# A change to a kernel

A Trainium2 kernel in raw Bass. Each change is traced through the code before it is run; then its result is given, and at the end why.

## The inputs

The reference program's inputs, by name, type and shape:

~~~text
x: float32 [2500, 256]
src: int32 [40000]
dst: int32 [40000]
edge_type_8: int32 [40000]
L0_gnn_W1: float32 [8, 256, 256]
L0_gnn_self_w1: float32 [256, 256]
L0_gnn_b1: float32 [256]
L0_gnn_W2: float32 [8, 256, 256]
L0_gnn_self_w2: float32 [256, 256]
L0_gnn_b2: float32 [256]
L0_ffn_gate_w: float32 [256, 8]
L0_ffn_gate_b: float32 [8]
L0_ffn_w1: float32 [8, 256, 1024]
L0_ffn_b1: float32 [8, 1024]
L0_ffn_w2: float32 [8, 1024, 256]
L0_ffn_b2: float32 [8, 256]
~~~

## The kernel

This version passes the check below. Parts that the changes do not touch are left out, as marked.

~~~python
from contextlib import ExitStack
import numpy as np
import concourse.bass as bass
from concourse import mybir
F32 = mybir.dt.float32
R32 = mybir.dt.float32r
I32 = mybir.dt.int32
U32 = mybir.dt.uint32
ALU = mybir.AluOpType
ACT = mybir.ActivationFunctionType
AX = mybir.AxisListType
N, D, R, E = 2500, 256, 8, 40000
P = 125
NK = N // P
H = D // 128
ROW = 2 * D + 2
TERMS = R + 1
CHUNKS = E // P
GROUP_CHUNKS = 16
GROUPS = CHUNKS // GROUP_CHUNKS
WIN = 16
KEYS = R * WIN
GROUP_WIN = 152
WINDOW_PASSES = -(-N // WIN)
NPAD = ((WINDOW_PASSES - 1) * WIN + GROUP_WIN + 127) // 128 * 128
EDGE_TILE, EDGE_TILES = 80, 4
RING = 16
HOTS = 8
OFFSETS = 8
SUMS = 4
STAGE = 8
STAGES = GROUP_CHUNKS // STAGE
SPAN = GROUP_WIN * R * H
POOL_ROWS = (3, 11, 19)
SUMMED_CREDIT = RING + 1
ADDED_CREDIT = SUMMED_CREDIT + 1
W_STEPS = R * H * H
SELF_BLOCKS = 5
SELF_COLS = N // SELF_BLOCKS
EPS = 1e-5
EXPERTS, FF = 8, 1024
FT = FF // 128
CAP = -(-5 * N // (4 * EXPERTS))
SLOT_TILE, SLOT_TILES = 98, 4
SLOTS = SLOT_TILE * SLOT_TILES
# ... lines 46 to 48 left out
GNN_AT = B2_AT + EXPERTS * H
BIASES = GNN_AT + 2 * H
NO_ROW = 8192
FLT_MAX = 3.4028234663852886e38
NAN_INF_TO = 10000.0
def w_steps_after(u):
    first, slots = 1, GROUP_CHUNKS - 3
    done = lambda v: min(W_STEPS, max(0, (v - first) * W_STEPS // slots))
    return range(done(u), done(u + 1))
def build(nc, io, out):
    with ExitStack() as ctx:
        def sb(name, shape, dt=F32):
            return ctx.enter_context(nc.sbuf_tensor(name, shape, dt))
        def sem(name):
            return ctx.enter_context(nc.semaphore(name))
        table = [nc.dram_tensor(f"table{l}", (N, D), F32, kind="Internal").ap() for l in range(2)]
        disp = nc.dram_tensor("dispatched", (EXPERTS * SLOTS, ROW), F32, kind="Internal").ap()
        rows = sb("rows", [P, NK, ROW])
        f_rows, x_rows = rows[:, :, 0:D], rows[:, :, D:2 * D]
# ... lines 68 to 79 left out
        stage = sb("stage", [P, STAGES, STAGE], U32)
        ident = sb("ident", [128, 128])
        tri = sb("tri", [P, P])
        ones = sb("ones", [1, 128])
        empty_rows = sb("empty_rows", [128, 2, ROW])
        zeros = empty_rows[:, 0, 0:2 * D]
        key_iota_i = sb("key_iota_i", [P, KEYS], I32)
# ... lines 87 to 89 left out
        bias_rows = sb("bias_rows", [BIASES, 128])
        bias_cols = sb("bias_cols", [128, BIASES])
        stats = sb("stats", [P, NK, 6])
        ln = sb("ln", [P, 8, NK])
        gate_w = sb("gate_w", [128, H, EXPERTS])
        gate_b = sb("gate_b", [P, EXPERTS])
        lg = sb("lg", [P, 4, NK, EXPERTS])
        picked = sb("picked", [P, EXPERTS, NK])
        counts = sb("counts", [P, EXPERTS, NK])
        tok = sb("tok", [P, 12, NK])
# ... lines 100 to 106 left out
        def in_turn(stack, name, shape, dt=F32):
            return stack.enter_context(nc.sbuf_tensor(name, shape, dt))
# ... lines 109 to 126 left out
        with nc.sbuf_tensor("mid_full", [128, FT, SLOTS], F32) as mid_full:
            pass
        mid_lo = sb("mid_lo", [128, FT, SLOTS], R32)
        def first_weights(w):
            return w[:, 0:2048].rearrange("p (h f) -> p h f", h=H)
        def second_weights(w):
            return w[:, 2048:4096].rearrange("p (t d) -> p t d", t=FT)
        bank = [ctx.enter_context(nc.psum_tensor(f"bank{i}", [128, 512], F32)) for i in range(8)]
        chunk_sum = [bank[4 + i][:, 0:H * KEYS].rearrange("p (h k) -> p h k", h=H) for i in range(SUMS)]
        edges_in, gate_in, bias_in = sem("edges_in"), sem("gate_in"), sem("bias_in")
# ... lines 137 to 144 left out
        var_ready, std_ready = sem("var_ready"), sem("std_ready")
        rows_ready = sem("rows_ready")
        rows_ready_p = sem("rows_ready_p")
        norm_ready = sem("norm_ready")
        turned, turned_used = sem("turned"), sem("turned_used")
        passes_ready = sem("passes_ready")
        disp_empty, disp_in, over_out = sem("disp_empty"), sem("disp_in"), sem("over_out")
        L = []
# ... lines 153 to 158 left out
                w_added=s("w_added"), self_done=s("self_done"), self_out=s("self_out"), cols_in=s("cols_in"),
                complete=s("complete"), relu=s("relu"), back=s("back"), back_a=s("back_a"), back_v=s("back_v"),
                claimed=s("claimed")))
        logits_done, scores_ready, exps_ready = sem("logits_done"), sem("scores_ready"), sem("exps_ready")
        totals_ready, before_ready = sem("totals_ready"), sem("before_ready")
        slots_ready = sem("slots_ready")
        pair = lambda name: [sem(f"{name}0"), sem(f"{name}1")]
# ... lines 166 to 172 left out
        def in_register(eng, value):
            return value if isinstance(value, int) else eng.snap(value)
        def passes_of(eng):
            eng.wait_ge(passes_ready, 1)
            return eng.value_load(passes_i[0:1, 0:1], min_val=1, max_val=WINDOW_PASSES)
        def strided_cols(buf, h, k0, nk):
            return buf[:, h, 0:N].rearrange("c (p k) -> c k p", k=NK)[:, k0:k0 + nk, :]
        def rows_normalised(eng, before, k):
            by_pool = sum(row < k for row in POOL_ROWS)
            eng.wait_ge(rows_ready, before * (NK - len(POOL_ROWS)) + k - by_pool)
            if by_pool:
                eng.wait_ge(rows_ready_p, before * len(POOL_ROWS) + by_pool)
        block = ctx.enter_context(nc.Block())
        @block.sync
        def _(sp):
            x_v = io["x"].rearrange("(p k) d -> p k d", k=NK)
            for i in range(4):
                sp.dma_start(x_rows[:, 5 * i:5 * i + 5, :], x_v[:, 5 * i:5 * i + 5, :]).then_inc(x_in[i], 16)
            sp.dma_start(bias_rows[0:B2_AT, :], io["L0_ffn_b1"].rearrange("e (t c) -> (e t) c", c=128))\
              .then_inc(bias_in, 16)
# ... lines 193 to 198 left out
            def load_weights(l, h):
                sp.dma_start(weights[l][:, h, 0:R, :],
                             io[f"L0_gnn_W{l + 1}"][:, h * 128:h * 128 + 128, :].rearrange("r c o -> c r o"))\
                  .then_inc(weights_in[l], 16)
                sp.dma_start(weights[l][:, h, R, :], io[f"L0_gnn_self_w{l + 1}"][h * 128:h * 128 + 128, :])\
                  .then_inc(weights_in[l], 16)
# ... lines 205 to 207 left out
            for i in range(5):
                rows_normalised(sp, 0, 4 * i + 4)
                sp.dma_start(t_v[:, 4 * i:4 * i + 4, :], f_rows[:, 4 * i:4 * i + 4, :]).then_inc(L[0]["table_in"], 16)
            sp.wait_ge(consts, 1)
            for i in range(EXPERTS):
# ... lines 213 to 215 left out
                for j in range(0, SLOT_TILES, 2):
                    sp.wait_ge(L[0]["w_done"], 2 * H + (2 * i + 1 + j // 2) * H)
                    sp.dma_start(disp[i * SLOTS:(i + 1) * SLOTS, :].rearrange("(p j) d -> p j d", j=SLOT_TILES)
                                 [:, j:j + 2, :], empty_rows[0:SLOT_TILE, :, :])\
                      .then_inc(disp_empty, 16)
            sp.dma_start(gate_w[:, :, :], io["L0_ffn_gate_w"].rearrange("(h c) e -> c h e", c=128)).then_inc(gate_in, 16)
            sp.dma_start(gate_b[:, :], io["L0_ffn_gate_b"].rearrange("(a e) -> a e", a=1).to_broadcast([P, EXPERTS]))\
              .then_inc(gate_in, 16)
            t_v = table[1].rearrange("(p k) d -> p k d", k=NK)
            for i in range(5):
                sp.wait_ge(L[0]["back_a"], i + 1)
                sp.wait_ge(L[0]["back_v"], i + 1)
                sp.dma_start(t_v[:, 4 * i:4 * i + 4, :], f_rows[:, 4 * i:4 * i + 4, :]).then_inc(L[1]["table_in"], 16)
            def load_w1(e):
                sp.dma_start(w_raw[:, 0:2048], io["L0_ffn_w1"][bass.ds(e, 1), :, :]
                             .rearrange("a (h c) f -> c (a h) f", c=128)).then_inc(w1_in, 16)
            def load_w2(e):
                sp.dma_start(w_raw[:, 2048:4096], io["L0_ffn_w2"][bass.ds(e, 1), :, :]
                             .rearrange("a (t c) d -> c (a t) d", c=128)).then_inc(w2_in, 16)
            def slot_part(e, first, last):
                return disp[bass.ds(e * SLOTS, SLOTS), first:last].rearrange("(p j) d -> p j d", j=SLOT_TILES)
            def load_ahead(e, v, more=True):
                if more:
                    sp.wait_ge(w1_split, e)
# ... lines 240 to 264 left out
        def _(pool):
# ... lines 266 to 282 left out
            def normalise(nth):
                pool.wait_ge(norm_ready, nth)
                for k in POOL_ROWS:
                    pool.tensor_scalar(f_rows[:, k, :], x_rows[:, k, :], ln[:, 0, k:k + 1], ln[:, 4, k:k + 1],
                                       ALU.subtract, ALU.mult).then_inc(rows_ready_p, 1)
            normalise(1)
            for l in range(2):
                S = L[l]
# ... lines 291 to 304 left out
                            ).then_inc(S["slot"][q], 16)
            normalise(2)
            pool.wait_ge(disp_empty, 2 * EXPERTS * 16)
            pool.wait_ge(slots_ready, 1)
            for k in range(NK):
                pool.indirect_dma_start(
                    disp, bass.IndirectOffsetOnAxis(ap=slot_to[:, k:k + 1], axis=0), rows[:, k, :], None,
                    bounds_check=EXPERTS * SLOTS - 1, oob_is_err=False).then_inc(disp_in, 16)
            for k in range(NK):
                pool.indirect_dma_start(
                    out, bass.IndirectOffsetOnAxis(ap=token_over[:, k:k + 1], axis=0), x_rows[:, k, :], None,
                    bounds_check=N - 1, oob_is_err=False).then_inc(over_out, 16)
            def send(half, v, part=None):
                e = half * 2 + v
                pool.wait_ge(y_result, e + 1 + (part or 0))
                pool.sem_inc(L[1]["claimed"], 1)
                for j in range(SLOT_TILES) if part is None else range(2 * part, 2 * part + 2):
                    pool.indirect_dma_start(
                        out, bass.IndirectOffsetOnAxis(ap=slot_info[v][:, j, 0:1], axis=0), y_out[v][:, j, :], None,
                        bounds_check=N - 1, oob_is_err=False).then_inc(y_sent[v], 16)
            with pool.Fori(0, EXPERTS // 2 - 1) as half:
                for v in range(2):
# ... lines 327 to 334 left out
        def _(act):
# ... lines 336 to 339 left out
            for j in range(3):
                nc.scalar.activation(edges_f[:, j], edges_i[:, j], ACT.Copy).then_inc(edges_as_f, 1)
            act.wait_ge(edges_turned, 3)
            nc.scalar.activation(edges_t[:, 0, 0:CHUNKS], bank[4][:P, 0:CHUNKS], ACT.Copy).then_inc(edges_copied, 1)
            nc.scalar.activation(edges_t[:, 1, 0:CHUNKS], bank[5][:P, 0:CHUNKS], ACT.Copy, scale=float(WIN), bias=1.0)\
                .then_inc(edges_copied, 1)
            nc.scalar.activation(edges_t[:, 2, CHUNKS:], bank[6][:P, 0:GROUP_CHUNKS], ACT.Copy)
            nc.scalar.activation(edges_t[:, 2, 0:CHUNKS], bank[6][:P, 0:CHUNKS], ACT.Copy).then_inc(edges_copied, 1)
            act.drain()
            def stage_indices(l, c, s):
                nc.scalar.activation(stage[:, s, :], edges_t[:, 2, bass.ds(c, STAGE)], ACT.Copy)\
                    .then_inc(L[l]["staged"], 1)
            def clear_accum(l, odd):
                nc.scalar.activation(
                    accum[:, bass.ds(odd * SPAN, SPAN)].rearrange("c (a b) -> c a b", b=GROUP_WIN),
                    zeros[:, None, 0:GROUP_WIN].to_broadcast([128, R * H, GROUP_WIN]), ACT.Copy)\
                    .then_inc(L[l]["zeroed"], 1)
# ... lines 357 to 361 left out
            nc.scalar.activation(bias_cols[:, :], bank[3][:, 0:BIASES], ACT.Copy)\
                .then_inc(bias_copied, 1)
            act.wait_ge(var_ready, 1)
            nc.scalar.activation(ln[:, 3, :], ln[:, 2, :], ACT.Sqrt).then_inc(std_ready, 1)
            def turned_out(first, count, per, dest):
                for i in range(count):
                    act.wait_ge(turned, first + i + 1)
                    nc.scalar.activation(dest(i), bank[4 + (first + i) % 4][:, 0:4 * per]
                                         .rearrange("c (k p) -> c k p", k=4), ACT.Copy).then_inc(turned_used, 1)
            def dest_cols(buf):
                return lambda i: strided_cols(buf, i % H, 4 * (i // H), 4)
            turned_out(0, 5 * H, P, dest_cols(cols[0]))
            for l in range(2):
                S = L[l]
                def stage_ahead(k, g, s):
                    act.wait_ge(S["slot"][(s + 1) * STAGE - 1], k * (GROUPS * 16) + g * 16 + 16)
                    stage_indices(l, g * GROUP_CHUNKS + (GROUP_CHUNKS + s * STAGE), s)
                def ahead(k, g):
                    for s in range(STAGES):
                        stage_ahead(k, g, s)
                    act.wait_ge(S["w_done"], k * (GROUPS * H) + g * H + 2 * H)
                    clear_accum(l, (g + 1) % 2)
                stage_ahead(0, 0, 0)
                act.wait_ge(bias_copied, 1)
                at = GNN_AT + H * l
                for i in range(SELF_BLOCKS * H):
# ... lines 388 to 403 left out
                if l == 0:
# ... lines 405 to 412 left out
                    act.wait_ge(S["back"], NK // 2)
                    nc.scalar.activation(cols[1][:, 1, 0:N], cols[1][:, 1, 0:N], ACT.Relu).then_inc(S["relu"], 1)
            def split_w1(e):
                act.wait_ge(w1_in, e * 16 + 16)
                nc.scalar.activation(w_hi[:, 0:2048], w_raw[:, 0:2048], ACT.Copy).then_inc(w1_hi, 1)
            act.wait_ge(L[1]["complete"], 1)
            split_w1(0)
            act.wait_ge(var_ready, 2)
            nc.scalar.activation(ln[:, 3, :], ln[:, 2, :], ACT.Sqrt).then_inc(std_ready, 1)
            turned_out(5 * H, 5 * H, P, dest_cols(cols[1]))
            act.wait_ge(scores_ready, 1)
            nc.scalar.activation(lg[:, 1], lg[:, 0], ACT.Exp).then_inc(exps_ready, 1)
            def slots_high(e):
                for h in range(H):
                    act.wait_ge(slots_turned, e * H + (h + 1))
                    nc.scalar.activation(slot_hi[:, h, :], bank[4 + h][:, 0:SLOTS], ACT.Copy).then_inc(slots_hi, 1)
            def expert(half, v, first=False, last=False):
                e = half * 2 + v
                for t in range(FT):
                    act.wait_ge(mid_done, e * FT + (t + 1))
                    nc.scalar.activation(mid_full[:, t, :], bank[t % 2][:, 0:SLOTS], ACT.Relu,
                                         bias=bias_cols[:, bass.ds(e * FT + t, 1)]).then_inc(mid_out, 1)
                    if t % 2:
                        if t == 1:
                            act.wait_ge(w2_in, e * 16 + 16)
                        at = 2048 + t // 2 * 512
                        nc.scalar.activation(w_hi[:, at:at + 512], w_raw[:, at:at + 512], ACT.Copy).then_inc(w2_hi, 1)
                if not last:
                    split_w1(e + 1)
                if not first:
                    scale(half - (1 - v), 1 - v)
                if not last:
                    slots_high(e + 1)
                for h in range(H):
                    act.wait_ge(y_done, e * H + (h + 1))
                    nc.scalar.activation(y_cols[:, h, :], bank[6 + h][:, 0:SLOTS], ACT.Identity,
                                         bias=bias_cols[:, bass.ds(B2_AT + e * H + h, 1)]).then_inc(y_cols_in, 1)
            def scale(half, v):
                e = half * 2 + v
                act.wait_ge(info_in[v], half * 16 + 16)
                for j in range(SLOT_TILES):
                    act.wait_ge(y_turned, e * 2 + (j // 2 + 1))
                    nc.scalar.activation(y_raw[v][:, j, :], bank[2 + j // 2][:SLOT_TILE, j % 2 * D:(j % 2 + 1) * D],
                                         ACT.Copy, scale=slot_info[v][:, j, 1:2].bitcast(F32)).then_inc(y_scaled, 1)
            slots_high(0)
            expert(0, 0, first=True)
# ... lines 459 to 466 left out
        def _(pe):
# ... lines 468 to 480 left out
            pe.wait_ge(bias_in, 4 * 16)
            nc.tensor.transpose(bank[3][:, 0:BIASES], bias_rows[:, :], ident[0:BIASES, 0:BIASES])\
                .then_inc(bias_turned, 1)
            def turn_rows(first, rows, ready):
                for i in range(5 * H):
                    k0, h, n = 4 * (i // H), i % H, first + i
                    rows_normalised(pe, ready, k0 + 4)
                    if i >= 4:
                        pe.wait_ge(turned_used, n - 3)
                    for j in range(4):
                        last = nc.tensor.transpose(bank[4 + n % 4][:, j * P:(j + 1) * P],
                                                   rows[:, k0 + j, h * 128:(h + 1) * 128], ident[0:P, 0:P])
                    last.then_inc(turned, 1)
            pe.wait_ge(edges_copied, 3)
            turn_rows(0, f_rows, 0)
            for l in range(2):
                S = L[l]
                pe.sem_inc(S["summed"], SUMMED_CREDIT)
                pe.sem_inc(S["w_done"], 2 * H)
                feats = cols[l]
                if l == 0:
                    pe.wait_ge(turned_used, 5 * H)
                else:
                    pe.wait_ge(L[0]["back_a"], 5)
                    pe.wait_ge(L[0]["back_v"], 5)
                def self_step(i):
                    b, ho = i // H, i % H
                    if i >= 2:
                        pe.wait_ge(S["self_out"], i - 1)
                    for h in range(H):
                        last = nc.tensor.matmul(bank[2 + i % 2][:, 0:SELF_COLS],
                                                weights[l][:, h, R, ho * 128:(ho + 1) * 128],
                                                feats[:, h, b * SELF_COLS:(b + 1) * SELF_COLS],
                                                start=(h == 0), stop=(h == H - 1))
                    last.then_inc(S["self_done"], 1)
                def weight_step(k, g, w):
                    ho, r, h = w // (R * H), w % (R * H) // H, w % H
                    if w == 0:
                        pe.wait_ge(S["added"], k * CHUNKS + g * GROUP_CHUNKS + ADDED_CREDIT)
                    if r == h == 0:
                        pe.wait_ge(S["w_added"], k * (GROUPS * H) + (g - 1) * H + (ho + 1))
                    at = ((g - 1) % 2) * SPAN + (h * R + r) * GROUP_WIN
                    ins = nc.tensor.matmul(bank[2 + ho][:, 0:GROUP_WIN], weights[l][:, h, r, ho * 128:(ho + 1) * 128],
                                           accum[:, bass.ds(at, GROUP_WIN)],
                                           start=(r == h == 0), stop=(w % (R * H) == R * H - 1))
                    if w % (R * H) == R * H - 1:
                        ins.then_inc(S["w_done"], 1)
                def group(k, g, between=lambda u: None):
                    chunks = in_register(pe, k * CHUNKS + g * GROUP_CHUNKS)
                    hots = in_register(pe, k * (CHUNKS + HOTS) + g * GROUP_CHUNKS)
                    gathers = in_register(pe, k * (GROUPS * 16) + g * 16)
                    for u in range(GROUP_CHUNKS):
                        q = u % RING
                        pe.wait_ge(S["slot"][q], gathers + 16)
                        pe.wait_ge(S["hot"], hots + (u + 1))
                        pe.wait_ge(S["added"], chunks + (u + ADDED_CREDIT - SUMS + 1))
                        for h in range(H):
                            last = nc.tensor.matmul(chunk_sum[u % SUMS][:, h, :], ring[:, q, h * 128:(h + 1) * 128],
                                                    hot[:, u % HOTS, :], start=True, stop=True)
                        last.then_inc(S["summed"], 1)
                        between(u)
                def self_steps(u):
                    if u == STAGE:
                        pe.wait_ge(weights_in[l], 2 * H * 16)
                        if l == 1:
                            pe.wait_ge(L[0]["relu"], 2)
                    for i in range(u - STAGE, u - STAGE + 1 if u < GROUP_CHUNKS - 1 else SELF_BLOCKS * H):
                        if i >= 0:
                            self_step(i)
                def one_pass(k, between=lambda u: None):
                    pe.wait_ge(S["starts"], k + 1)
                    nc.tensor.matmul(bank[0][:P, 0:CHUNKS], ones[0:1, 0:P], start_row[0:1, :], start=True, stop=True)\
                        .then_inc(S["starts_wide"], 1)
                    group(k, 0, between)
                    if isinstance(k, int):
                        pe.wait_ge(S["self_out"], SELF_BLOCKS * H)
                    with pe.Fori(1, GROUPS) as g:
                        def weight_steps(u):
                            for w in w_steps_after(u):
                                weight_step(k, g, w)
# ... lines 561 to 570 left out
                for i in range(NK // 2):
                    if i >= 4:
                        if l == 0 and i % 2 == 0:
                            pe.wait_ge(S["back_a"], (i - 4) // 2 + 1)
                        elif l == 0:
                            pe.wait_ge(S["back_v"], (i - 4) // 2 + 1)
                        else:
                            pe.wait_ge(S["back_v"], i - 3)
                    for j in range(4):
                        k0, h = 2 * i + j // H, j % H
                        last = nc.tensor.transpose(bank[4 + i % 4][:P, j * 128:(j + 1) * 128],
                                                   strided_cols(res, h, k0, 1)[:, 0, :], ident[:, :])
                    last.then_inc(S["back"], 1)
            pe.wait_ge(L[1]["back_v"], NK // 2)
            turn_rows(5 * H, f_rows, 1)
            pe.wait_ge(turned_used, 2 * 5 * H)
            pe.wait_ge(gate_in, 2 * 16)
            for k in range(NK):
                for h in range(H):
                    last = nc.tensor.matmul(bank[2][:P, k * EXPERTS:(k + 1) * EXPERTS],
                                            strided_cols(cols[1], h, k, 1)[:, 0, :], gate_w[:, h, :],
                                            start=(h == 0), stop=(h == H - 1))
            last.then_inc(logits_done, 1)
            pe.wait_ge(totals_ready, 1)
            nc.tensor.matmul(bank[3][:P, 0:EXPERTS], tri[:, :], counts[:, :, NK - 1], start=True, stop=True)\
                .then_inc(before_ready, 1)
            def products(to, hi, lo, x_hi, x_lo, first, last):
                nc.tensor.matmul(to, hi, x_hi, start=first, stop=False)
                nc.tensor.matmul(to, hi, x_lo, start=False, stop=False)
                return nc.tensor.matmul(to, lo, x_hi, start=False, stop=last)
            def turn_slots(half, v):
                pe.wait_ge(slot_rows_in[v], half * 16 + 16)
                for h in range(H):
                    for j in range(SLOT_TILES):
                        last = nc.tensor.transpose(bank[4 + h][:, j * SLOT_TILE:(j + 1) * SLOT_TILE],
                                                   slot_rows[v][:, j, h * 128:(h + 1) * 128],
                                                   ident[0:SLOT_TILE, 0:SLOT_TILE])
                    last.then_inc(slots_turned, 1)
            def turn_back(half, v):
                e = half * 2 + v
                pe.wait_ge(y_cols_in, e * H + H)
                if not (isinstance(e, int) and e == 0):
                    pe.wait_ge(y_scaled, e * SLOT_TILES)
                for j in range(SLOT_TILES):
                    for h in range(H):
                        at = j % 2 * D + h * 128
                        last = nc.tensor.transpose(bank[2 + j // 2][:SLOT_TILE, at:at + 128],
                                                   y_cols[:, h, j * SLOT_TILE:(j + 1) * SLOT_TILE], ident[:, :])
                    if j % 2:
                        last.then_inc(y_turned, 1)
            def expert(half, v, first=False, last_one=False):
                e = half * 2 + v
                pe.wait_ge(slots_split, e * H + H)
                pe.wait_ge(w1_split, e + 1)
                for t in range(FT):
                    if not first or t >= 2:
                        pe.wait_ge(mid_out, e * FT + (t - 1))
                    at = slice(t * 128, (t + 1) * 128)
                    for h in range(H):
                        last = products(bank[t % 2][:, 0:SLOTS],
                                        first_weights(w_hi)[:, h, at], first_weights(w_lo)[:, h, at],
                                        slot_hi[:, h, :], slot_lo[:, h, :], h == 0, h == H - 1)
                    last.then_inc(mid_done, 1)
                if not first:
                    turn_back(half - (1 - v), 1 - v)
                if not last_one:
                    turn_slots(half + v, 1 - v)
                for ho in range(H):
                    if not first:
                        pe.wait_ge(y_cols_in, e * H)
                    at = slice(ho * 128, (ho + 1) * 128)
                    for t in range(FT):
                        if ho == 0 and t % 2 == 0:
                            pe.wait_ge(mid_split, e * (FT // 2) + (t // 2 + 1))
                            pe.wait_ge(w2_split, e * (FT // 2) + (t // 2 + 1))
                        last = products(bank[6 + ho][:, 0:SLOTS],
                                        second_weights(w_hi)[:, t, at], second_weights(w_lo)[:, t, at],
                                        mid_hi[:, t, :], mid_lo[:, t, :], t == 0, t == FT - 1)
                    last.then_inc(y_done, 1)
# ... lines 650 to 659 left out
        def _(dve):
            V = nc.vector
# ... lines 662 to 666 left out
            V.tensor_reduce(spans[:, 0, :], edges_f[:, 0], AX.X, ALU.min)
            V.tensor_reduce(spans[:, 1, :], edges_f[:, 0], AX.X, ALU.max).then_inc(spans_done, 1)
            def layer_norm(nth, arrived):
                for k in range(NK):
                    arrived(k)
                    V.bn_stats(stats[:, k, :], x_rows[:, k, :])
                dve.drain()
                V.tensor_tensor(ln[:, 0, :], stats[:, :, 1], stats[:, :, 4], ALU.add)
                V.tensor_tensor(ln[:, 1, :], stats[:, :, 1], stats[:, :, 4], ALU.subtract)
                V.tensor_tensor(ln[:, 2, :], stats[:, :, 2], stats[:, :, 5], ALU.add)
                dve.drain()
                V.tensor_scalar(ln[:, 0, :], ln[:, 0, :], 0.5, None, ALU.mult)
                V.scalar_tensor_tensor(ln[:, 5, :], ln[:, 1, :], 0.25, ln[:, 1, :], ALU.mult, ALU.mult)
                V.tensor_scalar(ln[:, 2, :], ln[:, 2, :], 1.0 / D, EPS, ALU.mult, ALU.add)
                dve.drain()
                V.tensor_tensor(ln[:, 2, :], ln[:, 2, :], ln[:, 5, :], ALU.add).then_inc(var_ready, 1)
                dve.wait_ge(std_ready, nth)
                V.reciprocal(ln[:, 4, :], ln[:, 3, :])
                dve.drain()
                V.tensor_tensor(ln[:, 4, :], ln[:, 4, :], ln[:, 2, :], ALU.mult)
                dve.drain()
                V.tensor_tensor(ln[:, 4, :], ln[:, 4, :], ln[:, 3, :], ALU.add)
                dve.drain()
                V.tensor_scalar(ln[:, 4, :], ln[:, 4, :], 0.5, None, ALU.mult)
                dve.drain()
                V.reciprocal(ln[:, 4, :], ln[:, 4, :])
                dve.drain().then_inc(norm_ready, 1)
                for k in range(NK):
                    if k not in POOL_ROWS:
                        V.tensor_scalar(f_rows[:, k, :], x_rows[:, k, :], ln[:, 0, k:k + 1], ln[:, 4, k:k + 1],
                                        ALU.subtract, ALU.mult).then_inc(rows_ready, 1)
            layer_norm(1, lambda k: dve.wait_ge(x_in[k // 5], 16))
            dve.wait_ge(spans_turned, 1)
            V.tensor_copy(low, bank[0][0:1, 0:CHUNKS])
            def by_group(v):
                return v.rearrange("a (g c) -> a g c", c=GROUP_CHUNKS)
            def of_first(v):
                return by_group(v)[:, :, 0:1].to_broadcast([1, GROUPS, GROUP_CHUNKS])
# ... lines 705 to 723 left out
            V.tensor_scalar(passes_i[:, :], one_pass, float(1 - WINDOW_PASSES), float(WINDOW_PASSES),
                            ALU.mult, ALU.add).then_inc(passes_ready, 1)
            step, moved = flag[:, 5:6], flag[:, 6:7]
            for l in range(2):
                S = L[l]
# ... lines 729 to 732 left out
                def windows(k):
                    dve.drain()
                    V.tensor_scalar(start_row[:, :], first_start, moved, None, ALU.add).then_inc(S["starts"], 1)
                    dve.drain()
                    V.tensor_tensor(moved, moved, step, ALU.add)
# ... lines 738 to 756 left out
                def one_hot(c, u):
                    V.tensor_scalar(hot[:, u % HOTS, :], key_iota[:, :], key[:, bass.ds(c, 1)],
                                    None, ALU.is_equal).then_inc(S["hot"], 1)
                def add_chunk(chunks, buf, off, u):
                    at = accum[:, bass.ds(buf, SPAN)].rearrange("c (h r n) -> c h r n", h=H, r=R)\
                        [:, :, :, bass.ds(off, WIN)]
                    dve.wait_ge(S["summed"], chunks + (u + SUMMED_CREDIT + 1))
                    dve.wait_ge(S["added"], chunks + (u + ADDED_CREDIT))
                    V.tensor_tensor(at, chunk_sum[u % SUMS].rearrange("c h (r n) -> c h r n", r=R), at, ALU.add)\
                        .then_inc(S["added"], 1)
                def add_weighted(k, g, ho):
                    base = dve.value_load(base_i[0:1, bass.ds(g - 1, 1)], min_val=0, max_val=NPAD - GROUP_WIN)
                    at = res[:, ho, bass.ds(base, GROUP_WIN)]
                    dve.wait_ge(S["w_done"], k * (GROUPS * H) + g * H + (ho + 3))
                    dve.wait_ge(S["w_added"], k * (GROUPS * H) + g * H + ho)
                    V.tensor_tensor(at, bank[2 + ho][:, 0:GROUP_WIN], at, ALU.add).then_inc(S["w_added"], 1)
                def group(k, g, first=False):
                    chunks = in_register(dve, k * CHUNKS + g * GROUP_CHUNKS)
                    column = in_register(dve, g * GROUP_CHUNKS)
                    buf = in_register(dve, (g % 2) * SPAN)
                    for u in range(GROUP_CHUNKS):
                        if u % OFFSETS == 0:
                            dve.load(off_regs, off_i[0:1, bass.ds(column + u, OFFSETS)])
                            offs = [dve.snap(r, min_val=0, max_val=GROUP_WIN - WIN) for r in off_regs]
                        if u == 0:
                            dve.wait_ge(S["zeroed"], k * GROUPS + g + 1)
                        add_chunk(chunks, buf, offs[u % OFFSETS], u)
                        one_hot(column + (u + HOTS), u)
                        if l == 1 and isinstance(k, int) and first and u == SUMS:
                            V.tensor_scalar(cols[1][:, 0, 0:N], cols[1][:, 0, 0:N], 0.0, None, ALU.max)\
                                .then_inc(L[0]["relu"], 1)
                        if not first and u in (GROUP_CHUNKS // 2 + 1, GROUP_CHUNKS - 1):
                            add_weighted(k, g, int(u == GROUP_CHUNKS - 1))
# ... lines 790 to 808 left out
                if l == 0:
                    for i in range(1, NK // 2, 2):
                        dve.wait_ge(S["back"], i + 1)
                        V.tensor_scalar(f_rows[:, 2 * i:2 * i + 2, :],
                                        bank[4 + i % 4][:P, :].rearrange("p (k d) -> p k d", k=2), 0.0, None, ALU.max)\
                            .then_inc(S["back_v"], 1)
                else:
                    for i in range(NK // 2):
                        dve.wait_ge(S["back"], i + 1)
                        V.tensor_tensor(x_rows[:, 2 * i:2 * i + 2, :], x_rows[:, 2 * i:2 * i + 2, :],
                                        bank[4 + i % 4][:P, :].rearrange("p (k d) -> p k d", k=2), ALU.add)\
                            .then_inc(S["back_v"], 1)
            layer_norm(2, lambda k: dve.wait_ge(L[1]["back_v"], k // 2 + 1))
            def split_w1(e):
                dve.wait_ge(w1_hi, e + 1)
                V.tensor_tensor(w_lo[:, 0:2048], w_raw[:, 0:2048], w_hi[:, 0:2048].bitcast(F32), ALU.subtract)\
                    .then_inc(w1_split, 1)
            split_w1(0)
            wide = [P, NK, EXPERTS]
            dve.wait_ge(logits_done, 1)
            dve.wait_ge(gate_in, 2 * 16)
            V.tensor_tensor(lg[:, 0], bank[2][:P, 0:NK * EXPERTS].rearrange("p (k e) -> p k e", k=NK),
                            gate_b[:, None, :].to_broadcast(wide), ALU.add)
            dve.drain()
            V.tensor_reduce(tok[:, 0, :], lg[:, 0], AX.X, ALU.max)
            dve.drain()
            V.tensor_tensor(lg[:, 0], lg[:, 0], tok[:, 0, :, None].to_broadcast(wide), ALU.subtract)\
                .then_inc(scores_ready, 1)
            dve.wait_ge(exps_ready, 1)
            V.tensor_reduce(tok[:, 1, :], lg[:, 1], AX.X, ALU.add)
            dve.drain()
            V.reciprocal(tok[:, 2, :], tok[:, 1, :])
# ... lines 841 to 860 left out
            for e in range(EXPERTS):
                last = V.tensor_tensor_scan(counts[:, e, :], picked[:, e, :], zeros[:P, 0:NK], 0.0, ALU.add, ALU.add)
            last.then_inc(totals_ready, 1)
            dve.wait_ge(before_ready, 1)
            place = lg[:, 1].rearrange("p k e -> p (k e)").rearrange("p (e k) -> p e k", e=EXPERTS)
            V.tensor_tensor(place, counts[:, :, :],
                            bank[3][:P, 0:EXPERTS, None].to_broadcast([P, EXPERTS, NK]), ALU.add)
# ... lines 868 to 889 left out
            def result(half, v, tiles=slice(0, SLOT_TILES)):
                e = half * 2 + v
                dve.wait_ge(y_scaled, e * SLOT_TILES + tiles.stop)
                V.tensor_scalar(y_finite[:, tiles, :], y_raw[v][:, tiles, :], 0.0, 0.0, ALU.mult, ALU.is_equal)
                V.tensor_scalar(y_over[:, tiles, :], y_raw[v][:, tiles, :], FLT_MAX, NAN_INF_TO, ALU.is_gt, ALU.mult)
                V.tensor_scalar(y_under[:, tiles, :], y_raw[v][:, tiles, :], -FLT_MAX, -NAN_INF_TO, ALU.is_lt, ALU.mult)
                dve.drain()
                if not (isinstance(half, int) and half == 0):
                    dve.wait_ge(y_sent[v], half * (SLOT_TILES * 16))
                V.tensor_tensor(y_out[v][:, tiles, :], y_over[:, tiles, :], y_under[:, tiles, :], ALU.add)
                dve.drain()
                V.copy_predicated(y_out[v][:, tiles, :], y_finite[:, tiles, :], y_raw[v][:, tiles, :])
                dve.drain()
                dve.wait_ge(slot_res_in[v], half * 16 + 16)
                V.tensor_tensor(y_out[v][:, tiles, :], y_out[v][:, tiles, :], slot_res[v][:, tiles, :], ALU.add).then_inc(y_result, 1)
            def split_slots(e):
                for h in range(H):
                    dve.wait_ge(slots_hi, e * H + (h + 1))
                    V.tensor_tensor(slot_lo[:, h, :], bank[4 + h][:, 0:SLOTS], slot_hi[:, h, :].bitcast(F32),
                                    ALU.subtract).then_inc(slots_split, 1)
            def expert(half, v, first=False, last=False):
                e = half * 2 + v
                for q in range(FT // 2):
                    two = slice(2 * q, 2 * q + 2)
                    dve.wait_ge(mid_out, e * FT + (2 * q + 2))
                    V.tensor_copy(mid_hi[:, two, :], mid_full[:, two, :])
                    dve.drain()
                    V.tensor_tensor(mid_lo[:, two, :], mid_full[:, two, :], mid_hi[:, two, :].bitcast(F32),
                                    ALU.subtract).then_inc(mid_split, 1)
                    at = 2048 + q * 512
                    dve.wait_ge(w2_hi, e * 4 + (q + 1))
                    V.tensor_tensor(w_lo[:, at:at + 512], w_raw[:, at:at + 512], w_hi[:, at:at + 512].bitcast(F32),
                                    ALU.subtract).then_inc(w2_split, 1)
                if not last:
                    split_w1(e + 1)
                    split_slots(e + 1)
                if not first:
                    result(half - (1 - v), 1 - v)
            split_slots(0)
            expert(0, 0, first=True)
            expert(0, 1)
            with dve.Fori(1, EXPERTS // 2 - 1) as half:
# ... lines 932 to 937 left out
INPUTS = ["x", "src", "dst", "edge_type_8", "L0_gnn_W1", "L0_gnn_self_w1", "L0_gnn_b1", "L0_gnn_W2",
          "L0_gnn_self_w2", "L0_gnn_b2", "L0_ffn_gate_w", "L0_ffn_gate_b", "L0_ffn_w1", "L0_ffn_b1",
          "L0_ffn_w2", "L0_ffn_b2"]
SHAPES = {"x": (N, D), "src": (E,), "dst": (E,), "edge_type_8": (E,),
# ... lines 942 to 945 left out
def declare(nc):
    io = {n: nc.dram_tensor(f"in_{n}", SHAPES[n], I32 if n in ("src", "dst", "edge_type_8") else F32,
                            kind="ExternalInput").ap() for n in INPUTS}
    build(nc, io, nc.dram_tensor("out", (N, D), F32, kind="ExternalOutput").ap())
def kernel(**inputs):
    import concourse.bacc as bacc
    from concourse.bass_utils import run_bass_kernel_spmd
    nc = bacc.Bacc("TRN2", target_bir_lowering=False, num_devices=1)
    declare(nc)
    arrays = {f"in_{n}": np.ascontiguousarray(inputs[n]) for n in INPUTS}
    return run_bass_kernel_spmd(nc, [arrays], core_ids=[0]).results[0]["out"]
~~~

## The check

Each version is built for the chip and then run in the instruction-level simulator with its race detector on. The run must end, and the outputs must be finite and agree with the reference within bounds. A version can fail by a data race, a semaphore race, a deadlock, NaN or inf, wrong values, a read of memory that it has not written, or a refusal by the build. The simulator fills memory that was never written with NaN and refuses most reads of bytes that still belong to an earlier tile.

## Change 1, to the kernel above

~~~diff
--- before.py
+++ after.py
@@ -80,7 +80,7 @@
         stage = sb("stage", [P, STAGES, STAGE], U32)
         ident = sb("ident", [128, 128])
         tri = sb("tri", [P, P])
-        ones = sb("ones", [1, 128])
+        ones = sb("ones", [128, 128])
         empty_rows = sb("empty_rows", [128, 2, ROW])
         zeros = empty_rows[:, 0, 0:2 * D]
         key_iota_i = sb("key_iota_i", [P, KEYS], I32)
@@ -90,9 +90,12 @@
         bias_rows = sb("bias_rows", [BIASES, 128])
         bias_cols = sb("bias_cols", [128, BIASES])
         stats = sb("stats", [P, NK, 6])
-        ln = sb("ln", [P, 8, NK])
+        norms = sb("norms", [P, 2, 7, NK])
+        mean, inv_std = ([norms[:, n, i, :] for n in range(2)] for i in (0, 6))
         gate_w = sb("gate_w", [128, H, EXPERTS])
         gate_b = sb("gate_b", [P, EXPERTS])
+        norm_gate = sb("norm_gate", [P, NK + 1, EXPERTS])
+        gate_parts = sb("gate_parts", [P, 2, NK, EXPERTS])
         lg = sb("lg", [P, 4, NK, EXPERTS])
         picked = sb("picked", [P, EXPERTS, NK])
         counts = sb("counts", [P, EXPERTS, NK])
@@ -159,7 +162,8 @@
                 w_added=s("w_added"), self_done=s("self_done"), self_out=s("self_out"), cols_in=s("cols_in"),
                 complete=s("complete"), relu=s("relu"), back=s("back"), back_a=s("back_a"), back_v=s("back_v"),
                 claimed=s("claimed")))
-        logits_done, scores_ready, exps_ready = sem("logits_done"), sem("scores_ready"), sem("exps_ready")
+        gate_products, norm_gate_out = sem("gate_products"), sem("norm_gate_out")
+        scores_ready, exps_ready = sem("scores_ready"), sem("exps_ready")
         totals_ready, before_ready = sem("totals_ready"), sem("before_ready")
         slots_ready = sem("slots_ready")
         pair = lambda name: [sem(f"{name}0"), sem(f"{name}1")]
@@ -180,7 +184,7 @@
         def rows_normalised(eng, before, k):
             by_pool = sum(row < k for row in POOL_ROWS)
             eng.wait_ge(rows_ready, before * (NK - len(POOL_ROWS)) + k - by_pool)
-            if by_pool:
+            if by_pool + before:
                 eng.wait_ge(rows_ready_p, before * len(POOL_ROWS) + by_pool)
         block = ctx.enter_context(nc.Block())
         @block.sync
@@ -283,7 +287,8 @@
             def normalise(nth):
                 pool.wait_ge(norm_ready, nth)
                 for k in POOL_ROWS:
-                    pool.tensor_scalar(f_rows[:, k, :], x_rows[:, k, :], ln[:, 0, k:k + 1], ln[:, 4, k:k + 1],
+                    pool.tensor_scalar(f_rows[:, k, :], x_rows[:, k, :], mean[nth - 1][:, k:k + 1],
+                                       inv_std[nth - 1][:, k:k + 1],
                                        ALU.subtract, ALU.mult).then_inc(rows_ready_p, 1)
             normalise(1)
             for l in range(2):
@@ -305,6 +310,7 @@
                             ).then_inc(S["slot"][q], 16)
             normalise(2)
             pool.wait_ge(disp_empty, 2 * EXPERTS * 16)
+            rows_normalised(pool, 1, NK)
             pool.wait_ge(slots_ready, 1)
             for k in range(NK):
                 pool.indirect_dma_start(
@@ -362,7 +368,7 @@
             nc.scalar.activation(bias_cols[:, :], bank[3][:, 0:BIASES], ACT.Copy)\
                 .then_inc(bias_copied, 1)
             act.wait_ge(var_ready, 1)
-            nc.scalar.activation(ln[:, 3, :], ln[:, 2, :], ACT.Sqrt).then_inc(std_ready, 1)
+            nc.scalar.activation(norms[:, 0, 3, :], norms[:, 0, 2, :], ACT.Sqrt).then_inc(std_ready, 1)
             def turned_out(first, count, per, dest):
                 for i in range(count):
                     act.wait_ge(turned, first + i + 1)
@@ -381,6 +387,10 @@
                         stage_ahead(k, g, s)
                     act.wait_ge(S["w_done"], k * (GROUPS * H) + g * H + 2 * H)
                     clear_accum(l, (g + 1) % 2)
+                if l == 1:
+                    act.wait_ge(gate_products, 1)
+                    nc.scalar.activation(norm_gate[:, :, :], bank[2][:P, 0:(NK + 1) * EXPERTS]
+                                         .rearrange("p (k e) -> p k e", e=EXPERTS), ACT.Copy).then_inc(norm_gate_out, 1)
                 stage_ahead(0, 0, 0)
                 act.wait_ge(bias_copied, 1)
                 at = GNN_AT + H * l
@@ -418,8 +428,7 @@
             act.wait_ge(L[1]["complete"], 1)
             split_w1(0)
             act.wait_ge(var_ready, 2)
-            nc.scalar.activation(ln[:, 3, :], ln[:, 2, :], ACT.Sqrt).then_inc(std_ready, 1)
-            turned_out(5 * H, 5 * H, P, dest_cols(cols[1]))
+            nc.scalar.activation(norms[:, 1, 3, :], norms[:, 1, 2, :], ACT.Sqrt).then_inc(std_ready, 1)
             act.wait_ge(scores_ready, 1)
             nc.scalar.activation(lg[:, 1], lg[:, 0], ACT.Exp).then_inc(exps_ready, 1)
             def slots_high(e):
@@ -481,18 +490,26 @@
             pe.wait_ge(bias_in, 4 * 16)
             nc.tensor.transpose(bank[3][:, 0:BIASES], bias_rows[:, :], ident[0:BIASES, 0:BIASES])\
                 .then_inc(bias_turned, 1)
-            def turn_rows(first, rows, ready):
+            def turn_rows():
                 for i in range(5 * H):
-                    k0, h, n = 4 * (i // H), i % H, first + i
-                    rows_normalised(pe, ready, k0 + 4)
+                    k0, h = 4 * (i // H), i % H
+                    rows_normalised(pe, 0, k0 + 4)
                     if i >= 4:
-                        pe.wait_ge(turned_used, n - 3)
+                        pe.wait_ge(turned_used, i - 3)
                     for j in range(4):
-                        last = nc.tensor.transpose(bank[4 + n % 4][:, j * P:(j + 1) * P],
-                                                   rows[:, k0 + j, h * 128:(h + 1) * 128], ident[0:P, 0:P])
+                        last = nc.tensor.transpose(bank[4 + i % 4][:, j * P:(j + 1) * P],
+                                                   f_rows[:, k0 + j, h * 128:(h + 1) * 128], ident[0:P, 0:P])
                     last.then_inc(turned, 1)
+            def gate_product(columns, weight_sums=False):
+                pe.wait_ge(gate_in, 2 * 16)
+                for k in range(NK + int(weight_sums)):
+                    for h in range(H):
+                        what = strided_cols(columns, h, k, 1)[:, 0, :] if k < NK else ones[:, 0:P]
+                        last = nc.tensor.matmul(bank[2][:P, k * EXPERTS:(k + 1) * EXPERTS], what, gate_w[:, h, :],
+                                                start=(h == 0), stop=(h == H - 1))
+                last.then_inc(gate_products, 1)
             pe.wait_ge(edges_copied, 3)
-            turn_rows(0, f_rows, 0)
+            turn_rows()
             for l in range(2):
                 S = L[l]
                 pe.sem_inc(S["summed"], SUMMED_CREDIT)
@@ -544,6 +561,7 @@
                         pe.wait_ge(weights_in[l], 2 * H * 16)
                         if l == 1:
                             pe.wait_ge(L[0]["relu"], 2)
+                            pe.wait_ge(norm_gate_out, 1)
                     for i in range(u - STAGE, u - STAGE + 1 if u < GROUP_CHUNKS - 1 else SELF_BLOCKS * H):
                         if i >= 0:
                             self_step(i)
@@ -551,6 +569,8 @@
                     pe.wait_ge(S["starts"], k + 1)
                     nc.tensor.matmul(bank[0][:P, 0:CHUNKS], ones[0:1, 0:P], start_row[0:1, :], start=True, stop=True)\
                         .then_inc(S["starts_wide"], 1)
+                    if l == 1 and isinstance(k, int):
+                        gate_product(cols[0], weight_sums=True)
                     group(k, 0, between)
                     if isinstance(k, int):
                         pe.wait_ge(S["self_out"], SELF_BLOCKS * H)
@@ -581,16 +601,7 @@
                         last = nc.tensor.transpose(bank[4 + i % 4][:P, j * 128:(j + 1) * 128],
                                                    strided_cols(res, h, k0, 1)[:, 0, :], ident[:, :])
                     last.then_inc(S["back"], 1)
-            pe.wait_ge(L[1]["back_v"], NK // 2)
-            turn_rows(5 * H, f_rows, 1)
-            pe.wait_ge(turned_used, 2 * 5 * H)
-            pe.wait_ge(gate_in, 2 * 16)
-            for k in range(NK):
-                for h in range(H):
-                    last = nc.tensor.matmul(bank[2][:P, k * EXPERTS:(k + 1) * EXPERTS],
-                                            strided_cols(cols[1], h, k, 1)[:, 0, :], gate_w[:, h, :],
-                                            start=(h == 0), stop=(h == H - 1))
-            last.then_inc(logits_done, 1)
+            gate_product(cols[0])
             pe.wait_ge(totals_ready, 1)
             nc.tensor.matmul(bank[3][:P, 0:EXPERTS], tri[:, :], counts[:, :, NK - 1], start=True, stop=True)\
                 .then_inc(before_ready, 1)
@@ -667,6 +678,7 @@
             V.tensor_reduce(spans[:, 0, :], edges_f[:, 0], AX.X, ALU.min)
             V.tensor_reduce(spans[:, 1, :], edges_f[:, 0], AX.X, ALU.max).then_inc(spans_done, 1)
             def layer_norm(nth, arrived):
+                ln = norms[:, nth - 1]
                 for k in range(NK):
                     arrived(k)
                     V.bn_stats(stats[:, k, :], x_rows[:, k, :])
@@ -689,13 +701,15 @@
                 dve.drain()
                 V.tensor_scalar(ln[:, 4, :], ln[:, 4, :], 0.5, None, ALU.mult)
                 dve.drain()
-                V.reciprocal(ln[:, 4, :], ln[:, 4, :])
+                V.reciprocal(ln[:, 6, :], ln[:, 4, :])
                 dve.drain().then_inc(norm_ready, 1)
-                for k in range(NK):
+            def normalise(nth, first, last):
+                for k in range(first, last):
                     if k not in POOL_ROWS:
-                        V.tensor_scalar(f_rows[:, k, :], x_rows[:, k, :], ln[:, 0, k:k + 1], ln[:, 4, k:k + 1],
-                                        ALU.subtract, ALU.mult).then_inc(rows_ready, 1)
+                        V.tensor_scalar(f_rows[:, k, :], x_rows[:, k, :], mean[nth - 1][:, k:k + 1],
+                                        inv_std[nth - 1][:, k:k + 1], ALU.subtract, ALU.mult).then_inc(rows_ready, 1)
             layer_norm(1, lambda k: dve.wait_ge(x_in[k // 5], 16))
+            normalise(1, 0, NK)
             dve.wait_ge(spans_turned, 1)
             V.tensor_copy(low, bank[0][0:1, 0:CHUNKS])
             def by_group(v):
@@ -823,17 +837,32 @@
                 dve.wait_ge(w1_hi, e + 1)
                 V.tensor_tensor(w_lo[:, 0:2048], w_raw[:, 0:2048], w_hi[:, 0:2048].bitcast(F32), ALU.subtract)\
                     .then_inc(w1_split, 1)
-            split_w1(0)
             wide = [P, NK, EXPERTS]
-            dve.wait_ge(logits_done, 1)
+            parts = [gate_parts[:, i] for i in range(2)]
+            dve.wait_ge(norm_gate_out, 1)
+            V.tensor_tensor(parts[0], norm_gate[:, 0:NK, :], norms[:, 0, 4, :, None].to_broadcast(wide), ALU.mult)
+            V.tensor_tensor(tok[:, 8, :], mean[0], mean[1], ALU.subtract)
+            dve.drain()
+            V.tensor_tensor(parts[1], norm_gate[:, NK:NK + 1, :].to_broadcast(wide),
+                            tok[:, 8, :, None].to_broadcast(wide), ALU.mult)
+            dve.drain()
+            V.tensor_tensor(parts[0], parts[0], parts[1], ALU.add)
+            normalise(2, 0, 14)
+            dve.drain()
             dve.wait_ge(gate_in, 2 * 16)
-            V.tensor_tensor(lg[:, 0], bank[2][:P, 0:NK * EXPERTS].rearrange("p (k e) -> p k e", k=NK),
-                            gate_b[:, None, :].to_broadcast(wide), ALU.add)
+            dve.wait_ge(gate_products, 2)
+            V.tensor_tensor(lg[:, 0], bank[2][:P, 0:NK * EXPERTS].rearrange("p (k e) -> p k e", k=NK), parts[0],
+                            ALU.add)
+            dve.drain()
+            V.tensor_tensor(lg[:, 0], lg[:, 0], inv_std[1][:, :, None].to_broadcast(wide), ALU.mult)
+            dve.drain()
+            V.tensor_tensor(lg[:, 0], lg[:, 0], gate_b[:, None, :].to_broadcast(wide), ALU.add)
             dve.drain()
             V.tensor_reduce(tok[:, 0, :], lg[:, 0], AX.X, ALU.max)
             dve.drain()
             V.tensor_tensor(lg[:, 0], lg[:, 0], tok[:, 0, :, None].to_broadcast(wide), ALU.subtract)\
                 .then_inc(scores_ready, 1)
+            normalise(2, 14, 17)
             dve.wait_ge(exps_ready, 1)
             V.tensor_reduce(tok[:, 1, :], lg[:, 1], AX.X, ALU.add)
             dve.drain()
@@ -861,6 +890,7 @@
             for e in range(EXPERTS):
                 last = V.tensor_tensor_scan(counts[:, e, :], picked[:, e, :], zeros[:P, 0:NK], 0.0, ALU.add, ALU.add)
             last.then_inc(totals_ready, 1)
+            normalise(2, 17, NK)
             dve.wait_ge(before_ready, 1)
             place = lg[:, 1].rearrange("p k e -> p (k e)").rearrange("p (e k) -> p e k", e=EXPERTS)
             V.tensor_tensor(place, counts[:, :, :],
@@ -925,6 +955,7 @@
                     split_slots(e + 1)
                 if not first:
                     result(half - (1 - v), 1 - v)
+            split_w1(0)
             split_slots(0)
             expert(0, 0, first=True)
             expert(0, 1)
~~~

### Trace

1. The diff, in order.
 - `ones` grows from 1 to 128 partitions.
 - `ln` becomes `norms` [P, 2, 7, NK], with views `mean` (row 0) and `inv_std` (row 6).
 - New buffers are `norm_gate` [P, 21, 8] and `gate_parts` [P, 2, 20, 8].
 - `logits_done` gives way to `gate_products` and `norm_gate_out`.
 - `rows_normalised` also waits when `before` is 1. Pool calls it ahead of the scatter.
 - ACT: Sqrt operands are renamed, a copy of bank 2 is added at l == 1, and the second `turned_out` is removed.
 - PE: `turn_rows` is cut to the first use. `gate_product` runs in layer 1's first pass and again after the transposes back. A `norm_gate_out` wait is added at u == STAGE.
 - DVE: row normalisation leaves `layer_norm` and is split 0-14, 14-17, 17-20. The logits are rebuilt, and `split_w1(0)` moves down.

2. Is the algebra right? In `layer_norm`, row 4 ends as 0.5·(var·(1/s) + s), the refined standard deviation. The reciprocal now goes to row 6, so row 4 survives. Hence x = f1·row4 + mean0. The second norm's input is x + h2, so logits = inv1·(f1·W·row4 + (mean0 − mean1)·colsum(W) + h2·W) + b. The DVE lines form `parts[0]` = norm_gate·row 4, `parts[1]` = colsum·`tok[:, 8, :]`, their sum, plus bank 2, times `inv_std[1]`, plus `gate_b`. Every term and sign matches. Rounding differs only at fp32 level, although a near tie between experts could flip.

3. Does the column sum have valid inputs? For k = 20, `what` is `ones[:, 0:P]`, [128, 125], against `gate_w[:, h, :]`, [128, 8], accumulated over both h. This gives the sum over 256 features on 125 partitions. It needs all 128 partitions of `ones` written. The fill is in left-out lines that the diff does not alter. A fill of the whole tensor covers it; a fill of row 0 only would leave NaN. The printed lines do not decide which.

4. Does the first gate product see f1 in `cols[0]`? `turned_out(0, 5 * H, P, dest_cols(cols[0]))` writes it, and PE waited `turned_used` 10 at l == 0. Layer 1's features are `cols[1]`. The layer's result buffer `res` is assigned in left-out lines; layer 0's relu acts on `cols[1]`, which points to `cols[0]` for layer 1. Can layer 1's result overwrite f1 too early? ACT's self outputs come after its `wait_ge(gate_products, 1)`. DVE's additions need `w_done` from weight steps that PE issues after the product, and the Trainium skill says matmuls complete in program order. Columns 0:N are therefore safe against these writers.

5. Bank 2 in layer 1: width 21·8 = 168 columns, 672 bytes, within one 2 KiB bank. Each k opens and closes its group before the next, so `start` clearing the bank's bits harms no open sum; the Trainium skill states that only bits are cleared, not data. ACT copies after `gate_products` reaches 1. The next PE write to bank 2 is `self_step(0)` at u == 8, which now waits `norm_gate_out` 1. Chunks u = 0 to 7 use banks 4 to 7, so they cannot collide with ACT's read. Earlier layer 0 additions out of bank 2 feed the `res` that PE transposed back, and PE waits `back_a` and `back_v` 5 before this layer. That order stands.

6. Can the new ACT wait form a cycle? ACT at l == 1 waits for PE's product. PE needs `starts` from DVE, `gate_in` 32 and layer 0's `back_a`, `back_v`, all of which precede ACT's wait. `gate_in` comes from SP after at most `w_done` 2·2 + (14 + 1 + 1)·2 = 36. PE supplies the credit 4 plus 20 groups·2 = 44 in layer 0's first pass. SP therefore reaches the gate loads without layer 1. The first index staging for layer 1 must already precede `stage_ahead(0, 0, 0)`, because that call waits for slots to be filled. No cycle appears. The `isinstance(k, int)` test limits the product to the static first pass, so `gate_products` ends at exactly 2; this rests on one such call per layer, and the callers are left out.

7. The second product reads `cols[0]` after the transposes, when `res` holds h2. Removed with the old block are waits on `back_v` 10, on the normalised rows and on `turned_used` 20. Does bank 2 need them? Its last DVE read was `add_weighted`, whose sum the transposes already consumed. Banks 4 and 5 are next written by `turn_slots`, banks 6 and 7 by the `bank[6 + ho]` products in `expert`. PE first waits `totals_ready`, which DVE raises after its whole `back_v` loop. That also protects bank 3 for `before_ready`.

8. Could FFN buffers laid over `cols[0]` be written while PE still reads it? Allocations are partly left out. ACT's `split_w1(0)` runs after `complete`, when res was already still being transposed, so `w_hi` and `w_raw` had to avoid it before. DVE's `w_lo` write formerly followed only `back_v`; it now comes after the `gate_products` 2 wait. Slot buffers load after `slots_ready`, later still. The `w_lo` candidate closes with the move.

9. Does moving `split_w1(0)` starve anyone? `w1_split` gates PE's expert 0 and SP's `load_ahead`. DVE before it waits for `exps_ready` and `before_ready`, whose producers do not wait on `w1_split` in the printed lines. `split_slots(0)`, which needs slot rows, stays after it.

10. Rows. DVE's second round: rows 0-13 without 3 and 11 is 12, rows 14-16 is 3, rows 17-19 without 19 is 2; total 17. Pool waits `rows_ready` 17 + 20 − 3 = 34 and `rows_ready_p` 3 + 3 = 6, both exact. This precedes the scatter of `rows`, and covers Pool's own writes as well. In round one, `by_pool + before` equals the old test.

11. DVE neighbours: `parts[0]` and `tok[:, 8, :]` are drained before `parts[1]`; a drain precedes the sum, another follows `normalise(2, 0, 14)` before it is read, and each later step on `lg[:, 0]` has a drain. `mean[1]` and `inv_std[1]` are complete before `norm_ready`. One PSUM operand per instruction holds for the bank 2 addition. Rows 0 to 6 of `norms` cover every index used.

12. Space: `norms` adds 480 bytes, `norm_gate` 672, `gate_parts` 1280, 2432 in all per partition; `ones` already reserved its bytes. The total cannot be formed from the printed lines.

13. Forecast: nothing followed reaches a failure. The riskiest new access is the layer 1 use of bank 2 between product, ACT copy and self step; `pe.wait_ge(norm_gate_out, 1)` closes it. Residual risks are the unseen fill of `ones`, the unseen space total, and routing near ties. A pass is expected.

Verdict before the run: it passes the check (chance of passing: 81 in 100).

### Result

The version passed the check.

## Why change 1 passed

A near version failed with a data race:

~~~text
RaceCondition: Single-core race (core 0)
READ(cols1) without proper synchronization with prior op WRITE(cols1) which is Activation instruction #104, but this READ is only synchronized with Activation instructions through #100.
Prior Instruction I-883 : ACT Activation wait:S[back_0]>=10 out=[dt.float32@cols1_set+2688:[[5376, 128], [1, 2500]]] in=[dt.float32@cols1_set+2688:[[5376, 128], [1, 2500]], 0, 1, 0] func=ActivationFunctionType.Relu  update:S[relu_0]++1
[cut]
~~~

From that version to this one:

~~~diff
--- before.py
+++ after.py
@@ -571,5 +571,5 @@
                         .then_inc(S["starts_wide"], 1)
                     if l == 1 and isinstance(k, int):
-                        gate_product(feats, weight_sums=True)
+                        gate_product(cols[0], weight_sums=True)
                     group(k, 0, between)
                     if isinstance(k, int):
@@ -849,4 +849,5 @@
             V.tensor_tensor(parts[0], parts[0], parts[1], ALU.add)
             normalise(2, 0, 14)
+            dve.drain()
             dve.wait_ge(gate_in, 2 * 16)
             dve.wait_ge(gate_products, 2)
~~~

The easiest place to break is the buffer read by the first gate product. PE issues it in layer 1's first pass, before `group(k, 0, between)`. At that point `cols[1]` may still be under layer 0's relu: ACT rewrites its half `cols[1][:, 1, 0:N]` after `act.wait_ge(S["back"], NK // 2)`. PE's `pe.wait_ge(L[0]["relu"], 2)` comes only at `u == STAGE`, after the product.

The near version passed `feats`, which at l == 1 is `cols[1]`. Its message names that pair's writer: Relu I-883 on cols1, waiting `back_0` >= 10, with the reader synchronised only through Activation #100 instead of #104. The reading instruction is cut, but of the lines that differ only the gate product's operand touches `cols[1]`, so the reader is its matmul. The other added line, `dve.drain()` after `normalise(2, 0, 14)`, orders the sum into `parts[0]` before the bank 2 addition reads it; it plays no part in the reported race, and this pair of runs does not show what its absence alone does. `feats` would also give the wrong operand, since the algebra needs the first normalised rows; that part is not run.

The passing line `gate_product(cols[0], weight_sums=True)` reads what `turned_out(0, 5 * H, P, dest_cols(cols[0]))` wrote. PE waited `turned_used` for 5 * H = 10 at l == 0. ACT's `act.wait_ge(gate_products, 1)` stands before its layer 1 self outputs. The deciding rule, from the message and the code: a read needs a wait that covers its buffer's last writer when that writer is another engine, and `relu` is waited too late to cover `cols[1]`.

On a chip. No chip run of this version is shown, and a pass in the simulator leaves that open.

The trace in hindsight. The forecast was right. Step 4 decided it: it identified `cols[0]`, the `turned_used` 10 wait and ACT's `gate_products` wait. It did not name the hazard of reading `cols[1]` before its relu is awaited.

Step 8 is false in "formerly followed only `back_v`". In the old order `split_w1(0)` also followed `std_ready` 2, inside `layer_norm(2, ...)`, and its own wait on `w1_hi` 1.

The pass settles, for the simulator, the fill of `ones` (step 3), the space total (step 12) and routing near ties on the test's inputs (step 2). Steps 4, 6 and 8 leaned on left-out lines: the assignment of `res`, the callers of `one_pass`, and the overlay of FFN buffers.

To carry over. When a matmul is moved earlier into a pass, check for the exact buffer it reads that a wait on that buffer's last writer, such as an in-place relu on another engine, stands before the new place and not only before the later readers.
